# A change to a kernel

A Trainium2 kernel in raw Bass. Each change is traced through the code before it is run; then its result is given, and at the end why.

## The inputs

From the reference program:

~~~python
kernel_name = 'mk_macaron_d2_jaxref_r4_a55e92'
~~~

The reference program's inputs, by name, type and shape:

~~~text
L0_attn_x: float32 [8, 1024, 256]
L0_attn_W_qkv: float32 [256, 768]
L0_attn_W_o: float32 [256, 256]
L0_ffn_W_r: float32 [256, 256]
L0_ffn_W_k: float32 [256, 256]
L0_ffn_W_v: float32 [256, 256]
L0_ffn_mu_r: float32 [256]
L0_ffn_mu_k: float32 [256]
L1_attn_Wq: float32 [256, 256]
L1_attn_Wk: float32 [256, 256]
L1_attn_Wv: float32 [256, 256]
L1_attn_Wo: float32 [256, 256]
L1_ffn_W: float32 [256, 256]
L1_ffn_Wp: float32 [64, 256]
L1_ffn_bp: float32 [64]
L1_ffn_sim: float32 [64, 4]
L1_ffn_temp: float32 [1]
L1_ffn_Wd0: float32 [1, 256]
L1_ffn_Wu0: float32 [256, 1]
L1_ffn_Wd1: float32 [2, 256]
L1_ffn_Wu1: float32 [256, 2]
L1_ffn_Wd2: float32 [4, 256]
L1_ffn_Wu2: float32 [256, 4]
L1_ffn_Wd3: float32 [8, 256]
L1_ffn_Wu3: float32 [256, 8]
~~~

## The kernel

This version passes the check below. Parts that the changes do not touch are left out, as marked.

~~~python
import math
from contextlib import ExitStack
import numpy as np
import concourse.bass as bass
from concourse import mybir
F32 = mybir.dt.float32
F32R = mybir.dt.float32r
I32 = mybir.dt.int32
BF16 = mybir.dt.bfloat16
ALU = mybir.AluOpType
ACT = mybir.ActivationFunctionType
AX = mybir.AxisListType.X
P = 128
B, T, D = 8, 1024, 256
NB = B
H, DK = 16, 16
NT = T // P
KT = D // P
NP2 = NT // 2
CH = 512
NC = T // CH
G = 4
NG = H // G
HP = 32
PROJ = 64
RANKS = (1, 2, 4, 8)
NR = sum(RANKS)
NE = len(RANKS)
RW = PROJ + NR + NE
RS = 96
EPS = 1e-5
MASKED = -1e30
LOWEST = -3e38
PAD = 8
TERMS = 4
MROW = TERMS * DK
SROWS = MROW + 2
VP = DK + 1
VW = H * VP
NPX = 4
NSLOT = 5
ND = 6
def rope_table():
    inv = (1.0 / np.float32(10000.0) ** (np.arange(0, DK, 2, dtype=np.float32) / np.float32(DK))).astype(np.float32)
    freqs = np.outer(np.arange(T, dtype=np.float32), inv).astype(np.float32)
    emb = np.concatenate([freqs, freqs], -1)
    cos, sin = np.cos(emb), np.sin(emb)
    table = np.stack([cos[:, 0::2].T, cos[:, 1::2].T, -sin[:, 0::2].T, sin[:, 1::2].T], axis=1).astype(np.float32)
    return np.ascontiguousarray(table.reshape(DK // 2, 4, NC, CH).transpose(0, 2, 1, 3))
def macaron(nc, a, out):
    ctx = ExitStack()
    with ctx:
        def sb(name, shape, dt=F32):
            return ctx.enter_context(nc.sbuf_tensor(name, shape, dt))
        def sem(name):
            return ctx.enter_context(nc.semaphore(name))
# ... lines 57 to 69 left out
        mask01 = sb("mask01", [P, P])
# ... lines 71 to 98 left out
        KB = 256
        arena = sb("arena", [P, 93 * KB // 2])
        def ar(at, *shape):
            n = math.prod(shape)
            at = int(at * KB)
            v = arena[:, at:at + n]
            names = "abcd"[:len(shape)]
            return v.rearrange(f"p ({' '.join(names)}) -> p {' '.join(names)}", **dict(zip(names[1:], shape[1:]))) if len(shape) > 1 else v
# ... lines 107 to 115 left out
        scm = ar(27, G, CH)
# ... lines 117 to 146 left out
        bank = [ctx.enter_context(nc.psum_tensor(f"bank{i}", [P, 2 * CH], F32)) for i in range(4)]
        def ps(i, n=1):
            return bank[i // 2][:, (i % 2) * CH:(i % 2) * CH + n * CH]
# ... lines 150 to 159 left out
        q_d = nc.dram_tensor("q_halves", (NB * 4 * P, T), F32).ap()
        k_d = nc.dram_tensor("k_halves", (NB * 4 * P, T), F32).ap()
        v_d = nc.dram_tensor("v_rows", (NB * T, VW), F32).ap()
        y_d = nc.dram_tensor("y_rows", (NB * T, D), F32).ap()
        x_d = nc.dram_tensor("x_rows", (NB * T, D), F32).ap()
        zero_d = nc.inline_tensor(np.zeros((2, 2 * T), np.float32), name="zero_rows").ap()
        WDVE = ((0, wr0), (1, wk0), (2, wv0), (3, wq1), (4, wk1))
        WACT = ((5, wv1), (6, wf1), (7, wo1))
        with nc.allow_non_contiguous_dma(reason="small weights, once"), nc.Block() as block:
# ... lines 169 to 172 left out
                def load_raw(m):
                    sp.dma_start(raw[:, m], raws[m].rearrange("(k p) c -> p k c", p=P)).then_inc(w_raw[m], 16)
                def load_x(c):
                    sp.dma_start(x[:, 4 * c:4 * c + 4],
                                 a["L0_attn_x"][0].rearrange("(t p) c -> p t c", p=P)[:, 4 * c:4 * c + 4]).then_inc(w_x[c], 16)
# ... lines 178 to 190 left out
            def _(pool):
# ... lines 192 to 198 left out
                def select(t, op, fill, base, pattern, cm):
                    return nc.gpsimd.affine_select(out=t, in_=t, compare_op=op, fill=fill, base=base,
                                                   pattern=pattern, channel_multiplier=cm)
# ... lines 202 to 204 left out
                select(maskneg[:, CH - P:CH], ALU.is_ge, MASKED, 0, [[-1, P]], 1).then_inc(w_pool, 1)
                select(mask01[:], ALU.is_ge, 0.0, 0, [[1, P]], -1).then_inc(w_pool, 1)
                select(hmask[:], ALU.is_ge, 0.0, 0, [[-DK, H // KT]], 1).then_inc(w_pool, 1)
                pool.wait_ge(w_pool, 9)
# ... lines 209 to 227 left out
                def turn(m, dst):
                    pe.wait_ge(w_raw[m], 16)
                    for k in range(KT):
                        for o in range(KT):
                            last = nc.tensor.transpose(dst[:, k * D + o * P:k * D + (o + 1) * P], raw[:, m, o, k * P:(k + 1) * P],
                                                       ident[:])
                    last.then_inc(w_tr, 1)
# ... lines 235 to 281 left out
            def _(dve):
# ... lines 283 to 285 left out
                nc.vector.tensor_scalar(rsim[0:PROJ, 4, 1:2], rsim[0:PROJ, 1, 0:1], math.log(1.0 / 0.01), None,
                                        ALU.min).then_inc(w_temp, 1)
                nc.vector.tensor_tensor(rsim[0:PROJ, 3], rsim[0:PROJ, 0], rsim[0:PROJ, 0], ALU.mult).then_inc(w_sq, 1)
                dve.wait_ge(w_pool, 5)
                nc.vector.tensor_scalar(rbp[0:PROJ, :], ones[0:PROJ, :], rsim[0:PROJ, 2, 0:1], None, ALU.mult).then_inc(w_rbp, 1)
                def place(m, w):
                    dve.wait_ge(w_tr, m + 1)
                    if m in (3, 4):
                        for k in range(KT):
                            last = nc.vector.tensor_copy(w[:, k].rearrange("p (o i h) -> p o i h", o=2, i=DK // 2),
                                                         ps(m)[:, k * D:(k + 1) * D].rearrange("p (h i o) -> p o i h", o=2, i=DK // 2))
                    else:
                        last = nc.vector.tensor_copy(w[:].rearrange("p k c -> p (k c)"), ps(m))
                    last.then_inc(w_cp, 1)
# ... lines 300 to 302 left out
                dve.wait_ge(w_mem, 2)
                nc.vector.tensor_copy(rawu[:, :, :, 0:NR], rawu1[:, :, 0:NR].unsqueeze(2).broadcast_to([P, KT, 4, NR])).then_inc(w_rep, 1)
                place(*WDVE[2])
                dve.wait_ge(w_sum, 1)
# ... lines 307 to 317 left out
                nc.vector.scalar_tensor_tensor(out=rsim[0:PROJ, 6], in0=rsim[0:PROJ, 0], scalar=rsim[0:PROJ, 4, 0:1],
                                               in1=rsim[0:PROJ, 5], op0=ALU.mult, op1=ALU.mult).then_inc(w_sim, 1)
                dve.wait_ge(w_mean, KT)
                for k in range(KT):
# ... lines 322 to 347 left out
        NTU = len(tunits)
# ... lines 349 to 359 left out
        NSU = len(sunits)
        NU = NTU * NG
        DIAG = [u for u, (c, kb, hp) in enumerate(tunits) if kb >= 4 * c]
        LEAD = 30
        FT = 120
        F_AT = [(FT * b + 4, FT * b + 26) for b in range(NB)]
        SX = 129
        S_END = SX + NU * NB + 8
        CORE_TICKS = {}
        STEPS = [1, 1, 1, 1, 1, 1, 0, 1, 1, 1, 1, 0, 1, 1, 1, 1, 1, 0, 0, 1, 1, 1, 1, 0, 0, 0, 1, 1, 0, 1, 0, 2, 2, 1, 0, 1, 1, 1, 1, 1, 1, 0, 1, 1, 1, 1, 0, 1, 1, 0, 1, 1, 1, 1, 1, 1, 1, 0, 1, 1, 1, 1, 1, 0, 1, 1, 0, 1, 1, 1, 1, 0, 1, 1, 1, 1, 0, 1, 0, 1, 1, 1, 1, 1, 1, 1, 0, 0, 2, 1, 1, 1, 1, 1, 1, 1, 0, 1, 1, 1, 1, 0, 1, 1, 0, 1, 1, 0, 0, 1, 1, 1, 1, 1, 1, 1, 0, 1, 1, 1]
# ... lines 370 to 372 left out
        G_AT = [FT * (b + 3) + 0 for b in range(NB - 2)] + [1014, 1134]
        G_AT = [(at, at + 3) for at in G_AT]
        NTICK = G_AT[-1][1] + 30
        score_at = {}
        max_tr_at = {}
        FIRST = 4
        USES = [0, 2, 2, 2, 1, 2, 1, 2, 0, 2, 2, 3, 1, 1, 1, 2, 1, 2, 1, 2, 1, 2, 1, 2, 1, 2, 2, 2, 0, 2, 1, 2, 0, 2, 0, 3, 2, 2, 1, 2, 1, 2, 1, 2, 1, 2, 2, 2, 0, 2, 1, 2, 1, 2, 1, 2, 1, 2, 1, 2, 2, 2, 0, 2, 1, 2, 1, 2, 1, 2, 1, 2, 1, 2, 1, 2, 1, 2, 1, 2, 1, 2, 1, 2, 1, 2, 2, 2, 1, 1, 2, 2, 0, 2, 1, 2]
# ... lines 380 to 393 left out
        def width(c, kb):
            return CH - max(0, kb - 4 * c) * P
        def slot(g, hp):
            return (2 * g + hp) % NSLOT
        def loads(g, hp):
            return (2 * g + hp) // NSLOT + 1
        def tokens(dram, b, c):
            return dram[b * T + c * CH:b * T + (c + 1) * CH].rearrange("(t p) c -> p t c", p=P)
        x_all = a["L0_attn_x"].rearrange("b t c -> (b t) c")
        out_all = out.rearrange("b t c -> (b t) c")
        def idle(n):
            for _ in range(n):
                yield
        if True:
            with nc.Block() as block:
                ftab = {}
                rtab = {}
                def f_take(*key):
                    n = len(ftab)
                    ftab[key] = n
                    if n >= 3:
                        nc.tensor.wait_ge(f_free[n % 3], n // 3)
                    return ps(5 + n % 3)
                def f_bank(*key):
                    return ps(5 + ftab[key] % 3)
                def f_filled(eng, *key):
                    eng.wait_ge(s["f_full"], ftab[key] + 1)
                def f_freed(*key):
                    return f_free[ftab[key] % 3]
                def f_gone(eng, *key):
                    eng.wait_ge(f_free[ftab[key] % 3], ftab[key] // 3 + 1)
                def r_take(*key):
                    n = len(rtab)
                    rtab[key] = n
                    if n >= 2:
                        nc.tensor.wait_ge(s["r_used"], n - 1)
                    return ps(3 + n % 2)
                def r_bank(*key):
                    return ps(3 + rtab[key] % 2)
                def r_filled(eng, *key):
                    eng.wait_ge(s["r_full"], rtab[key] + 1)
                def xv(q):
                    return xnT[q][:, :, PAD:PAD + CH] if q < NC else xnTG[q - NC]
                def xq(q):
                    return x[:, 4 * q:4 * q + 4] if q < NC else xt[:, q - NC]
# ... lines 439 to 458 left out
                def ln_pe(q, b, n, src):
                    yield from idle(3)
                    nc.tensor.wait_ge(s["xn"][q], 4 * norms(q, b, n) + 4)
                    for k in range(KT):
                        bk = f_take(q, b, "xT", n, k)
                        for t in range(4):
                            last = nc.tensor.transpose(bk[:, t * P:(t + 1) * P], src[:, t, k * P:(k + 1) * P], ident[:])
                        last.then_inc(s["f_full"], 1)
                    yield
                    yield
                def norms(q, b, n):
                    return 5 * b + n if q < NC else b
                def xT_ready(eng, q, b, n):
                    for k in range(KT):
                        f_gone(eng, q, b, "xT", n, k)
# ... lines 474 to 476 left out
                    def gate(h):
                        nc.tensor.wait_ge(s["mix"][c], 8 * b + 4 * f + 2)
                        bk = f_take(c, b, "k", f, h)
                        for m in range(KT):
                            for k in range(KT):
                                last = mm(bk[:, m * D:(m + 1) * D], wk0[:, k, m * P:(m + 1) * P], xmA[:, h, k], start=k == 0,
                                          stop=k == KT - 1)
                        last.then_inc(s["f_full"], 1)
                    def recept(p):
                        nc.tensor.wait_ge(s["mix"][c], 8 * b + 4 * f + 4)
                        bk = f_take(c, b, "r", f, p)
                        for i in range(2):
                            for k in range(KT):
                                last = mm(bk[:, i * D:(i + 1) * D], xmB[:, p, k, i * P:(i + 1) * P], wr0[:, k], start=k == 0,
                                          stop=k == KT - 1)
                        last.then_inc(s["f_full"], 1)
                    def project(p):
                        nc.tensor.wait_ge(s["kact"][c], 4 * b + 2 * f + p + 1)
                        bk = f_take(c, b, "o", f, p)
                        for i in range(2):
                            for k in range(KT):
                                last = mm(bk[:, i * D:(i + 1) * D], kact[:, p, k, i * P:(i + 1) * P], wv0[:, k], start=k == 0,
                                          stop=k == KT - 1)
                        last.then_inc(s["f_full"], 1)
# ... lines 501 to 513 left out
                def lin_pe(c, b):
# ... lines 515 to 537 left out
                    def scores(j, half):
                        for k in range(KT):
                            f_gone(nc.tensor, c, b, "khT", k)
                        nc.tensor.wait_ge(s["qbd"][c], 8 * b + 2 * j + 2)
                        bks = [f_take(c, b, "sc", j, 2 * half + i) for i in range(2)]
                        for k in range(KT):
                            for i in range(2):
                                rows = slice(HP * (2 * half + i), HP * (2 * half + i + 1))
                                last = mm(bks[i][:, k * D:(k + 1) * D], khT[rows, k, j * P:(j + 1) * P], qbd[rows, j % 2, k],
                                          start=k == 0, stop=k == KT - 1, skip_group_check=True)
                                if k == KT - 1:
                                    last.then_inc(s["f_full"], 1)
                    def state(j):
                        if 4 * c + j == NT - 1:
                            return
                        nc.tensor.wait_ge(s["vs"][c], 4 * b + j + 1)
                        bk = f_take(c, b, "st", j)
                        for k in range(KT):
                            last = mm(bk[:, k * P:(k + 1) * P], kh[:, j, k * P:(k + 1) * P],
                                      vlin[:, j, 4 * k:4 * k + 4].rearrange("p q (s d) -> p q s d", d=DK)[:, :, 0:3:2], start=True, stop=True)
                        last.then_inc(s["f_full"], 1)
                    def outputs(j):
                        t = 4 * c + j
                        if t == 1:
                            f_gone(nc.tensor, 0, b, "st", 0)
                        elif t:
                            nc.tensor.wait_ge(s["st"], 6 * b + t - 1)
                        nc.tensor.wait_ge(s["vs"][c], 4 * b + j + 1)
                        for i in range(2):
                            f_gone(nc.tensor, c, b, "sc", j, i)
                        nc.tensor.wait_ge(s["sel"][c], 8 * b + 2 * j + 2)
                        bk = f_take(c, b, "y", j)
                        if t:
                            for k in range(KT):
                                mm(bk[:, k * P:(k + 1) * P], ssb[:, (t - 1) % 2, k], qT[:, k, j * P:(j + 1) * P], start=k == 0,
                                   stop=False, skip_group_check=True)
                        vrow = vlin[:, j].rearrange("p q d -> p (q d)")
                        for k in range(KT):
                            for o in range(2):
                                for r in range(G):
                                    at = 3 * DK * (4 * k + r) + DK * o
                                    last = mm(bk[HP * r:HP * (r + 1), k * P:(k + 1) * P], vrow[:, at:at + HP],
                                              scm[:, r, (2 * k + o) * P:(2 * k + o + 1) * P], start=t == 0 and k == 0 and o == 0,
                                              stop=o == 1, skip_group_check=True, tile_position=(0, HP * r))
                        last.then_inc(s["f_full"], 1)
                    def project(p):
                        for j in (2 * p, 2 * p + 1):
                            f_gone(nc.tensor, c, b, "y", j)
                        bk = f_take(c, b, "lo", p)
                        for i in range(2):
                            for k in range(KT):
                                last = mm(bk[:, i * D:(i + 1) * D], yT[:, k, (2 * p + i) * P:(2 * p + i + 1) * P], wo0[:, k],
                                          start=k == 0, stop=k == KT - 1)
                        last.then_inc(s["f_full"], 1)
# ... lines 592 to 622 left out
                    nc.tensor.transpose(bk[:, 0:P], dg[:, e].rearrange("p t r -> p (t r)"), ident[:]).then_inc(s["f_full"], 1)
# ... lines 624 to 640 left out
                    def heads(w, qk, m):
                        bk = f_take(c, b, "qk", qk, m)
                        for k in range(KT):
                            last = mm(bk, w[:, k, m * P:(m + 1) * P], xn[:, k], start=k == 0, stop=k == KT - 1)
                        last.then_inc(s["f_full"], 1)
# ... lines 646 to 660 left out
                def front_pe(c, b):
                    yield from ffn_pe(c, b, 0)
                    yield from lin_pe(c, b)
                    yield from ffn_pe(c, b, 1)
                    yield from exp_pe(c, b, 3)
                    yield from qkv_pe(c, b)
# ... lines 667 to 690 left out
                def score(g, i):
                    h, blocks = sunits[i]
                    b_ = slot(g, h // 2)
                    nc.tensor.wait_ge(stack_in[b_], 16 * ND * loads(g, h // 2))
                    bk = r_take("s", g, i)
                    for qb, k0, n, col in blocks:
                        last = mm(bk[:, col:col + n], stq[b_][:, h % 2, qb * P:(qb + 1) * P], stk[b_][:, h % 2, k0:k0 + n],
                                  start=True, stop=True)
                    last.then_inc(s["r_full"], 1)
# ... lines 700 to 750 left out
                def _(pe):
                    weave(core_pe, front_pe, tail_pe)
                def ln_dve(q, b, n, dst, ready):
# ... lines 754 to 764 left out
                    for t in range(4):
                        nc.vector.tensor_scalar(dst[:, t], xs[:, t], mv[:, q, t, 0:1], rstd[:, q, t:t + 1], ALU.subtract,
                                                ALU.mult).then_inc(s["xn"][q], 1)
                    yield
                    yield
                    yield
                def updated(q, b, n):
                    nc.vector.wait_ge(s["xu"][q], 4 * b + n)
                def ffn_dve(c, b, f):
                    def ready():
                        if f:
                            for p in range(2):
                                f_gone(nc.vector, c, b, "lo", p)
                        elif b:
                            nc.vector.wait_ge(s["xin"][c], 16 * b)
                        else:
                            nc.vector.wait_ge(w_x[c], 16)
# ... lines 782 to 791 left out
                    for p in range(2):
# ... lines 793 to 795 left out
                        nc.vector.scalar_tensor_tensor(out=tv, in0=tv, scalar=1.0, in1=f_bank(c, b, "o", f, p), op0=ALU.add,
                                                       op1=ALU.mult).then_inc(f_freed(c, b, "o", f, p), 1)
                        f_gone(nc.vector, c, b, "o", f, p)
                        xs = xq(c)[:, 2 * p:2 * p + 2]
# ... lines 800 to 802 left out
                def rsqrt(y, v, tmp, done, count):
                    end = count + NEWTON - 1
                    def then(ins):
                        nonlocal count
                        count += 1
                        ins.then_inc(done, 1)
                        nc.vector.wait_ge(done, count)
                    then(nc.vector.tensor_scalar(tmp.bitcast(I32), v.bitcast(I32), 1, None, ALU.logical_shift_right))
                    then(nc.vector.tensor_scalar(y.bitcast(I32), tmp.bitcast(I32), -1.0, float(0x5f3759df), ALU.mult, ALU.add))
                    for _ in range(3):
                        then(nc.vector.scalar_tensor_tensor(out=tmp, in0=y, scalar=-0.5, in1=y, op0=ALU.mult, op1=ALU.mult))
                        then(nc.vector.tensor_tensor(tmp, tmp, v, ALU.mult))
                        then(nc.vector.scalar_tensor_tensor(out=y, in0=tmp, scalar=1.5, in1=y, op0=ALU.add, op1=ALU.mult))
                    assert count == end
                NEWTON = 12
                def lin_dve(c, b):
                    yield from ln_dve(c, b, 1, xns, lambda: updated(c, b, 2))
                    yield from idle(4)
                    for j in range(4):
                        nc.vector.wait_ge(s["ksq"][c], 4 * b + j + 1)
                        nc.vector.reduce_sum(kvar[:, j], ksq[:, j % 2].rearrange("p (h d) -> p h d", h=H), AX).then_inc(s["kvar"][c], 1)
                        yield
                    nc.vector.wait_ge(s["kvar"][c], 4 * b + 4)
                    kvf, krf, ktf = (v[:].rearrange("p t h -> p (t h)") for v in (kvar, krs, ktmp))
                    nc.vector.tensor_scalar(kvf, kvf, EPS, None, ALU.add).then_inc(s["newton"][c], 1)
                    nc.vector.wait_ge(s["newton"][c], NEWTON * b + 1)
                    rsqrt(krf, kvf, ktf, s["newton"][c], NEWTON * b + 1)
                    yield
                    def masked(j):
                        if c == 0 and j == 0 and b >= 3:
                            for o in range(NC):
                                nc.vector.wait_ge(s["xout"][o], 16 * (b - 2))
                        elif c == 0 and j == 0 and b:
                            nc.vector.wait_ge(s["qkout"][1], 64 * b)
                        for i in range(2):
                            f_filled(nc.vector, c, b, "sc", j, i)
                            nc.vector.tensor_tensor(scm[:, i].rearrange("p (j c) -> p j c", j=G),
                                                    f_bank(c, b, "sc", j, i).rearrange("p (j c) -> p j c", j=G),
                                                    mask01[:].unsqueeze(1).broadcast_to([P, G, P]), ALU.mult).then_inc(
                                                        f_freed(c, b, "sc", j, i), 1)
                    def state(j):
                        t = 4 * c + j
                        if t == NT - 1:
                            return
                        f_filled(nc.vector, c, b, "st", j)
                        if t >= 2:
                            nc.vector.wait_ge(s["st"], 6 * b + t - 1)
                        nc.vector.tensor_tensor(smask if t else ssb[:, 0],
                                                f_bank(c, b, "st", j)[:, 0:D].rearrange("p (k c) -> p k c", k=KT),
                                                bdmask[:].rearrange("p h d -> p (h d)").unsqueeze(1).broadcast_to([P, KT, P]),
                                                ALU.mult).then_inc(f_freed(c, b, "st", j), 1)
                    def added(p):
                        f_filled(nc.vector, c, b, "lo", p)
                        xs = xq(c)[:, 2 * p:2 * p + 2]
                        nc.vector.tensor_tensor(xs, xs, f_bank(c, b, "lo", p).rearrange("p (t c) -> p t c", t=2), ALU.add).then_inc(
                            f_freed(c, b, "lo", p), 1)
                    for j in range(4):
                        if j == 3:
                            added(0)
                        yield
                        masked(j)
                        yield
                        state(j)
                        yield
                    yield from idle(3)
                    added(1)
                    yield
                def exp_dve(q, b, n, ready):
                    e = 1 if q == 3 else 0
                    step = 17 * b
                    def then(ins, wait=True):
                        nonlocal step
                        step += 1
                        ins.then_inc(s["es"][q], 1)
                        if wait:
                            nc.vector.wait_ge(s["es"][q], step)
                    def row(i):
                        return wide[:, e, i].rearrange("p (t e) -> p t e", t=4)
                    def one(i):
                        return narrow[:, e, i]
                    def over(v):
                        return v.unsqueeze(2).broadcast_to([P, 4, NE])
                    yield from ln_dve(q, b, n, xns if q < NC else xnsG[q - NC], ready)
                    yield
                    f_filled(nc.vector, q, b, "rt")
                    rt = f_bank(q, b, "rt")[:, 0:4 * RS].rearrange("p (t c) -> p t c", t=4)
                    then(nc.vector.tensor_tensor(projb[e], rt[:, :, 0:PROJ], bpb[:].unsqueeze(1).broadcast_to([P, 4, PROJ]), ALU.add), False)
                    then(nc.vector.tensor_tensor(row(0), rt[:, :, PROJ + NR:RW], bsb[:].unsqueeze(1).broadcast_to([P, 4, NE]), ALU.add),
                         False)
                    nc.vector.tensor_copy(dg[:, e, :, 0:NR], rt[:, :, PROJ:PROJ + NR]).then_inc(f_freed(q, b, "rt"), 1)
                    yield
                    yield
# ... lines 895 to 920 left out
                    for p in range(2):
                        f_filled(nc.vector, q, b, "up", p)
                        xs = xq(q)[:, 2 * p:2 * p + 2]
                        nc.vector.scalar_tensor_tensor(out=xs, in0=f_bank(q, b, "up", p).rearrange("p (t c) -> p t c", t=2), scalar=0.5,
                                                       in1=xs, op0=ALU.mult, op1=ALU.add).then_inc(f_freed(q, b, "up", p), 1)
                        yield
                def both(eng, q, b, stage):
                    for p in range(2):
                        f_gone(eng, q, b, stage, p)
                def qkv_dve(c, b):
                    def ready():
                        both(nc.vector, c, b, "up")
                        both(nc.vector, 1, b, "lo")
                    yield from ln_dve(c, b, 4, xnsq, ready)
                    def rope(qk, m):
                        f_filled(nc.vector, c, b, "qk", qk, m)
                        src = f_bank(c, b, "qk", qk, m)
                        nc.vector.wait_ge(s[f"rope_in{c}"], 16 * b + 16)
                        nc.vector.tensor_tensor(ra[:, m], src, ropet[:, c, m], ALU.mult).then_inc(s["rab"][c], 1)
                        nc.vector.tensor_tensor(rb[:, 1 - m], src, ropet[:, c, 3 - m], ALU.mult).then_inc(f_freed(c, b, "qk", qk, m), 1)
                    def low(qk):
                        nc.vector.wait_ge(s["rhi"][c], 2 * b + qk + 1)
                        if qk:
                            nc.vector.wait_ge(s["qkout"][c], 64 * b + 32)
                        elif c:
                            nc.vector.wait_ge(s["qkout"][0], 64 * b + 64)
                        nc.vector.tensor_tensor(rlo.bitcast(F32R), ra, rhi, ALU.subtract).then_inc(s["rlo"][c], 1)
                    yield
# ... lines 949 to 964 left out
                def front_dve(c, b):
                    yield from ffn_dve(c, b, 0)
                    yield from lin_dve(c, b)
                    yield from ffn_dve(c, b, 1)
                    yield from exp_dve(c, b, 3, lambda: updated(c, b, 4))
                    yield from qkv_dve(c, b)
                def tail_dve(q, b):
                    c = q - NC
                    yield from idle(7)
                    for p in range(2):
                        nc.vector.wait_ge(s["gx"][c], 16 * b + 16)
                        f_filled(nc.vector, q, b, "so", p)
                        xs = xq(q)[:, 2 * p:2 * p + 2]
                        nc.vector.tensor_tensor(xs, xs, f_bank(q, b, "so", p).rearrange("p (t c) -> p t c", t=2), ALU.add).then_inc(
                            f_freed(q, b, "so", p), 1)
                        yield
                    yield from exp_dve(q, b, 0, lambda: both(nc.vector, q, b, "so"))
                    yield
                def negate(g):
                    r_filled(nc.vector, "m", g)
                    mt = r_bank("m", g)[0:G * NT, 0:P]
                    if g >= 2:
                        nc.vector.wait_ge(max_in[g % 2], 64 * (g // 2))
                    nc.vector.tensor_scalar(mhi[:, g % 2], mt, -1.0, None, ALU.mult).then_inc(s["m_hl"], 1)
                    nc.vector.wait_ge(s["m_hl"], g + 1)
                    nc.vector.scalar_tensor_tensor(out=mlo[:, g % 2], in0=mt, scalar=-1.0, in1=mhi[:, g % 2].bitcast(F32),
                                                   op0=ALU.mult, op1=ALU.subtract).then_inc(s["r_used"], 1)
                def finish(g, c):
                    yu = NC * g + c
                    yt = r_bank("y", g, c).rearrange("p (b j r) -> p b j r", b=4, j=G)
                    r_filled(nc.vector, "y", g, c)
                    nc.vector.reciprocal(yrec[:, c], yt[:, :, :, DK]).then_inc(s["y_rec"], 1)
                    nc.vector.wait_ge(s["y_rec"], yu + 1)
                    if g:
                        nc.vector.wait_ge(s["y_out"][c], 16 * g)
                    nc.vector.tensor_tensor(yst[:, c].rearrange("p b (j d) -> p b j d", j=G), yt[:, :, :, 0:DK],
                                            yrec[:, c].unsqueeze(3).broadcast_to([P, 4, G, DK]), ALU.mult).then_inc(s["r_used"], 1)
                def core_dve(t, part):
                    if (t, part) in score_at:
# ... lines 1004 to 1025 left out
                def _(dve):
                    weave(core_dve, front_dve, tail_dve, 1)
                def ln_act(q, b, n):
                    yield from idle(4)
                    for k in range(KT):
                        f_filled(nc.scalar, q, b, "xT", n, k)
                        nc.scalar.copy(xv(q)[:, k], f_bank(q, b, "xT", n, k)).then_inc(f_freed(q, b, "xT", n, k), 1)
                    yield
                def ffn_act(c, b, f):
# ... lines 1035 to 1048 left out
                    def relu(h):
                        f_filled(nc.scalar, c, b, "k", f, h)
                        nc.scalar.activation(kact[:, h].rearrange("p m t -> p (m t)"), f_bank(c, b, "k", f, h),
                                             ACT.Relu).then_inc(f_freed(c, b, "k", f, h), 1)
                    def square(h):
                        v = kact[:, h].rearrange("p m t -> p (m t)")
                        f_gone(nc.scalar, c, b, "k", f, h)
                        nc.scalar.activation(v, v, ACT.Square).then_inc(s["kact"][c], 1)
                    def gate(p):
                        f_filled(nc.scalar, c, b, "r", f, p)
                        nc.scalar.activation(th[:, p].rearrange("p t c -> p (t c)"), f_bank(c, b, "r", f, p), ACT.Tanh,
                                             scale=0.5).then_inc(f_freed(c, b, "r", f, p), 1)
                    relu(0)
                    yield
# ... lines 1063 to 1072 left out
                def lin_act(c, b):
                    yield from ln_act(c, b, 1)
                    yield
                    for m in range(KT):
                        if c:
                            f_filled(nc.scalar, 0, b, "y", 3)
                        f_filled(nc.scalar, c, b, "q", m)
                        nc.scalar.copy(qT[:, m], f_bank(c, b, "q", m)).then_inc(f_freed(c, b, "q", m), 1)
                        yield
                    for j in range(4):
                        if j >= 2:
                            nc.scalar.wait_ge(s["kvar"][c], 4 * b + j - 1)
                        elif c:
                            nc.scalar.wait_ge(s["kvar"][0], 4 * b + 4)
                        if c == 0 and j == 0:
                            nc.scalar.wait_ge(s["lz"], b + 1)
                        f_filled(nc.scalar, c, b, "kv", j)
                        bk = f_bank(c, b, "kv", j)
                        nc.scalar.activation(ksq[:, j % 2], bk[:, 0:D], ACT.Square, scale=DK ** -0.5).then_inc(s["ksq"][c], 1)
                        nc.scalar.copy(kh[:, j], bk[:, 0:D])
                        nc.scalar.copy(vlin[:, j].rearrange("p q (s d) -> p q s d", d=DK)[:, :, 0:3:2],
                                       bk[:, D:2 * D].rearrange("p (q s d) -> p q s d", s=2, d=DK)).then_inc(f_freed(c, b, "kv", j), 1)
                        yield
                    for k in range(KT):
                        f_filled(nc.scalar, c, b, "khT", k)
                        nc.scalar.copy(khT[:, k], f_bank(c, b, "khT", k)).then_inc(f_freed(c, b, "khT", k), 1)
                        yield
                    def raw(j):
                        if c == 0 and j == 0 and b >= 3:
                            for o in range(NC):
                                nc.scalar.wait_ge(s["xout"][o], 16 * (b - 2))
                        elif c == 0 and j == 0 and b:
                            nc.scalar.wait_ge(s["qkout"][1], 64 * b)
                        for i in (2, 3):
                            f_filled(nc.scalar, c, b, "sc", j, i)
                            nc.scalar.copy(scm[:, i], f_bank(c, b, "sc", j, i)).then_inc(f_freed(c, b, "sc", j, i), 1)
                    def heads_out(j):
                        f_filled(nc.scalar, c, b, "y", j)
                        nc.scalar.copy(yT[:, :, j * P:(j + 1) * P],
                                       f_bank(c, b, "y", j)[:, 0:D].rearrange("p (k c) -> p k c", k=KT)).then_inc(f_freed(c, b, "y", j), 1)
                    for j in range(4):
                        yield
                        if j:
                            heads_out(j - 1)
                        yield
                        raw(j)
                        yield
                    yield
                    heads_out(3)
                    yield
                    yield
                    yield
                def exp_act(q, b, n):
                    e = 1 if q == 3 else 0
                    yield from ln_act(q, b, n)
# ... lines 1128 to 1137 left out
                    for t in range(4):
                        last = nc.scalar.activation(dgT[e][:, t], f_bank(q, b, "dgT")[:, 0:P], ACT.Copy, scale=tmask[:, t:t + 1])
                    last.then_inc(f_freed(q, b, "dgT"), 1)
                    yield
                    yield from idle(3)
                def qkv_act(c, b):
                    yield from ln_act(c, b, 4)
                    yield from idle(3)
                    def rows(p):
                        if p == 0:
                            nc.scalar.wait_ge(s["vone"][0], b + 1)
                            if c:
                                nc.scalar.wait_ge(s["vout"][0], 16 * b + 16)
                        f_filled(nc.scalar, c, b, "v1", p)
                        nc.scalar.copy(vst[:, 2 * p:2 * p + 2, :, 0:DK],
                                       f_bank(c, b, "v1", p).rearrange("p (t h d) -> p t h d", t=2, h=H)).then_inc(f_freed(c, b, "v1", p), 1)
                    def high(qk):
                        nc.scalar.wait_ge(s["rr"][c], 2 * b + qk + 1)
                        if qk:
                            nc.scalar.wait_ge(s["qkout"][c], 64 * b + 32)
                        elif c:
                            nc.scalar.wait_ge(s["qkout"][0], 64 * b + 64)
                        nc.scalar.copy(rhi.bitcast(F32R), ra).then_inc(s["rhi"][c], 1)
                    rows(0)
# ... lines 1162 to 1169 left out
                def front_act(c, b):
                    yield from ffn_act(c, b, 0)
                    yield from lin_act(c, b)
                    yield from ffn_act(c, b, 1)
                    yield from exp_act(c, b, 3)
                    yield from qkv_act(c, b)
                def tail_act(q, b):
                    c = q - NC
                    yield from idle(5)
                    for k in range(KT):
                        f_filled(nc.scalar, q, b, "yT", k)
                        nc.scalar.copy(yT1[c][:, k], f_bank(q, b, "yT", k)).then_inc(f_freed(q, b, "yT", k), 1)
                    yield
                    yield from idle(3)
                    yield from exp_act(q, b, 0)
                    yield
# ... lines 1186 to 1203 left out
                def _(act):
                    weave(core_act, front_act, tail_act)
                def ln_pool(q, b, n):
                    yield
                    nc.gpsimd.wait_ge(s["ln"][q], 8 * norms(q, b, n) + 8)
                    nc.gpsimd.tensor_scalar(varep[:, q], mv[:, q, :, 1], EPS, None, ALU.add).then_inc(s["rs"][q], 1)
                    nc.gpsimd.wait_ge(s["rs"][q], 2 * norms(q, b, n) + 1)
                    nc.gpsimd.tensor_tensor(rstd[:, q], varep[:, q], mhalf[:], ALU.pow).then_inc(s["rs"][q], 1)
                    yield
                    yield from idle(3)
                def ffn_pool(c, b, f):
                    yield from ln_pool(c, b, 2 * f)
                    xT_ready(nc.gpsimd, c, b, 2 * f)
                    if b and f == 0 and c == 0:
                        nc.gpsimd.wait_ge(s["vout"][1], 16 * b)
                    if c:
                        nc.gpsimd.wait_ge(s["carry"], 2 * b + f + 1)
                    for k in range(KT):
                        nc.gpsimd.tensor_scalar(xmB[:, :, k], xnT[c][:, k, PAD - 1:PAD - 1 + CH].rearrange("p (h t) -> p h t", h=2),
                                                mu[:, 1, 1, k:k + 1], zcol[:], ALU.mult, ALU.add).then_inc(s["mixr"][c], 1)
                    yield
                    yield from idle(8)
                def lin_pool(c, b):
                    yield from ln_pool(c, b, 1)
                    if c == 0:
                        nc.gpsimd.memset(vlin[:, :, :, DK:2 * DK], 0.0).then_inc(s["lz"], 1)
                    yield from idle(7)
                    def spread_heads(j):
                        if c == 0 and j == 0 and b >= 3:
                            f_filled(nc.gpsimd, 3, b - 3, "up", 1)
                        if j == 0:
                            for m in range(KT):
                                f_gone(nc.gpsimd, c, b, "q", m)
                        if j >= 2:
                            f_filled(nc.gpsimd, c, b, "sc", j - 2, 3)
                        for o in range(2):
                            nc.gpsimd.tensor_scalar(qbd[:, j % 2, :, o], qT[:, :, j * P:(j + 1) * P], pmask[:, o:o + 1], zcol[:],
                                                    ALU.mult, ALU.add).then_inc(s["qbd"][c], 1)
                    def scaled(j):
                        if j == 0:
                            nc.gpsimd.wait_ge(s["newton"][c], NEWTON * b + NEWTON)
                        f_gone(nc.gpsimd, c, b, "kv", j)
                        v = vlin[:, j].rearrange("p q (s d) -> p q s d", d=DK)[:, :, 0:3:2]
                        nc.gpsimd.tensor_tensor(v, v, krs[:, j].rearrange("p (q s) -> p q s", s=2).unsqueeze(3).broadcast_to([P, H // 2, 2, DK]),
                                                ALU.mult).then_inc(s["vs"][c], 1)
                    def select(j):
                        for i in (2, 3):
                            f_gone(nc.gpsimd, c, b, "sc", j, i)
                            v = scm[:, i].rearrange("p (j c) -> p j c", j=G)
                            nc.gpsimd.affine_select(out=v, in_=v, compare_op=ALU.is_ge, fill=0.0, base=0, pattern=[[0, G], [1, P]],
                                                    channel_multiplier=-1).then_inc(s["sel"][c], 1)
                    def state(j):
                        t = 4 * c + j
                        if t == 0 or t == NT - 1:
                            return
                        f_gone(nc.gpsimd, c, b, "st", j)
                        if t >= 2:
                            nc.gpsimd.wait_ge(s["st"], 6 * b + t - 1)
                            f_filled(nc.gpsimd, (t - 1) // 4, b, "y", (t - 1) % 4)
                        else:
                            f_gone(nc.gpsimd, 0, b, "st", 0)
                        nc.gpsimd.tensor_tensor(ssb[:, t % 2], ssb[:, (t - 1) % 2], smask, ALU.add).then_inc(s["st"], 1)
                    spread_heads(0)
                    yield
                    spread_heads(1)
                    yield
                    for j in range(4):
                        if j == 0:
# ... lines 1272 to 1281 left out
                def exp_pool(q, b, n):
                    e = 1 if q == 3 else 0
                    yield from ln_pool(q, b, n)
                    yield from idle(4)
                    nc.gpsimd.wait_ge(s["es"][q], 17 * b + 3)
                    nc.gpsimd.tensor_scalar(narrow[:, e, 0], narrow[:, e, 0], 1e-24, None, ALU.max).then_inc(s["ep"][q], 1)
                    nc.gpsimd.wait_ge(s["ep"][q], 2 * b + 1)
                    nc.gpsimd.tensor_tensor(narrow[:, e, 1], narrow[:, e, 0], mhalf[:], ALU.pow).then_inc(s["ep"][q], 1)
                    yield
                    yield from idle(8)
# ... lines 1292 to 1299 left out
                    def add(qk):
                        nc.gpsimd.wait_ge(s["rab"][c], 4 * b + 2 * qk + 2)
                        for m in range(KT):
                            f_gone(nc.gpsimd, c, b, "qk", qk, m)
                        nc.gpsimd.tensor_tensor(ra, ra, rb, ALU.add).then_inc(s["rr"][c], 1)
# ... lines 1305 to 1310 left out
                def front_pool(c, b):
                    yield from ffn_pool(c, b, 0)
                    yield from lin_pool(c, b)
                    yield from ffn_pool(c, b, 1)
                    yield from exp_pool(c, b, 3)
                    yield from qkv_pool(c, b)
                def tail_pool(q, b):
                    yield from idle(9)
                    yield from exp_pool(q, b, 0)
                    yield
                ROWS = [(stq[i], 0.0) for i in range(2, NSLOT)] + [(stk[i], 1.0) for i in range(3, NSLOT)]
                def core_pool(t, part):
                    if part == 0 and t >= 20 and t % 5 == 0 and t // 5 - 4 < len(ROWS):
                        i = t // 5 - 4
                        st, v = ROWS[i]
                        nc.gpsimd.memset(st.bitcast(F32), v).then_inc(s["rows"], 1)
                    u = t - SX - 1
                    if part == 0 and 0 <= u < NU * NB and u % NTU in DIAG:
                        nc.gpsimd.wait_ge(s["exp_done"], 2 * u + 2)
                        v = pexp[:, u % NPX, :, 0:P]
                        nc.gpsimd.affine_select(out=v, in_=v, compare_op=ALU.is_ge, fill=0.0, base=0, pattern=[[0, 2], [1, P]],
                                                channel_multiplier=-1).then_inc(s["causal"], 1)
                @block.gpsimd
                def _(pool):
                    weave(core_pool, front_pool, tail_pool)
                def batch_rows(dram, b):
                    return dram[b * 4 * P:(b + 1) * 4 * P]
                def stack_load(g, hp):
                    b, h = g // NG, G * (g % NG) + 2 * hp
                    b_ = slot(g, hp)
                    nc.sync.dma_start(stq[b_][MROW:SROWS].bitcast(F32).rearrange("p h t -> p (h t)"), zero_d).then_inc(stack_in[b_], 16)
                    qr, kr = (batch_rows(d, b).rearrange("(x h) t -> x (h t)", h=H)[:, T * h:T * (h + 2)] for d in (q_d, k_d))
                    for st, r, src in ((stq[b_], 0, qr[0:2 * DK]), (stk[b_], 0, kr[0:2 * DK]), (stq[b_], 2, qr[0:2 * DK]),
                                       (stk[b_], 2, kr[DK:2 * DK]), (stk[b_], 3, kr[0:DK])):
                        nc.sync.dma_start(st[DK * r:DK * r + src.shape[0]].bitcast(F32).rearrange("p h t -> p (h t)"), src).then_inc(
                            stack_in[b_], 16)
# ... lines 1347 to 1352 left out
                def core_sp(t, part):
# ... lines 1354 to 1368 left out
                    for g, hp in load_at.get(t, ()):
                        n = 2 * g + hp
                        b = g // NG
                        for o in range(NC):
                            sp.wait_ge(s["qkout"][o], 64 * b + 64)
                        if n >= NSLOT:
                            old = (n - NSLOT) // 2
# ... lines 1376 to 1388 left out
                def front_sp(c, b):
                    sp = nc.sync
                    yield from idle(52)
                    if c == 0:
# ... lines 1393 to 1395 left out
                        for o in range(NC):
                            sp.dma_start(ropet[:, o].rearrange("p a t -> p (a t)"),
                                         rope_d[:, o].rearrange("i a t -> i (a t)").unsqueeze(1).broadcast_to([DK // 2, H, 4 * CH])).then_inc(
                                s[f"rope_in{o}"], 16)
                        yield from idle(7)
# ... lines 1401 to 1410 left out
                    def halves(dram, qk):
                        cs = slice(c * CH, (c + 1) * CH)
                        v = batch_rows(dram, b).rearrange("(s o r) t -> s r o t", s=2, o=2)
                        sp.wait_ge(s["rhi"][c], 2 * b + qk + 1)
                        sp.dma_start(v[0][:, :, cs], rhi).then_inc(s["qkout"][c], 16)
                        sp.wait_ge(s["rlo"][c], 2 * b + qk + 1)
                        sp.dma_start(v[1][:, :, cs], rlo).then_inc(s["qkout"][c], 16)
                    halves(q_d, 0)
                    both(sp, c, b, "v1")
# ... lines 1420 to 1423 left out
                def tail_sp(q, b):
                    c = q - NC
                    sp = nc.sync
                    for o in range(NC):
                        sp.wait_ge(s["qkout"][o], 64 * min(b + 3, NB))
                    sp.wait_ge(s["y_out"][c], 16 * NG * (b + 1))
                    if b:
                        for o in range(NC):
                            sp.wait_ge(s["xout"][o], 16 * b)
                    sp.dma_start(yG[c], tokens(y_d, b, c)).then_inc(s["gy"][c], 16)
                    yield
# ... lines 1435 to 1438 left out
                    both(sp, q, b, "up")
                    sp.dma_start(tokens(out_all, b, c), xt[:, c]).then_inc(s["xout"][c], 16)
                    yield
                @block.sync
                def _(sp):
                    weave(core_sp, front_sp, tail_sp)
                    for c in range(NC):
                        sp.wait_ge(s["xout"][c], 16 * NB)
_INS = (["L0_attn_x", "L0_attn_W_qkv", "L0_attn_W_o", "L0_ffn_W_r", "L0_ffn_W_k", "L0_ffn_W_v", "L0_ffn_mu_r",
         "L0_ffn_mu_k", "L1_attn_Wq", "L1_attn_Wk", "L1_attn_Wv", "L1_attn_Wo", "L1_ffn_W", "L1_ffn_Wp", "L1_ffn_bp",
         "L1_ffn_sim", "L1_ffn_temp"] + [f"L1_ffn_W{k}{e}" for e in range(NE) for k in "du"])
def kernel(**inputs):
# ... lines 1451 to 1454 left out
    for name in _INS:
        arr = np.ascontiguousarray(inputs[name])
        arrays[f"in_{name}"] = arr
        aps[name] = nc.dram_tensor(f"in_{name}", arr.shape, mybir.dt.from_np(arr.dtype), kind="ExternalInput").ap()
    out = nc.dram_tensor("out_0", (B, T, D), F32, kind="ExternalOutput").ap()
# ... lines 1460 to 1463 left out
~~~

## The check

Each version is built for the chip and then run in the instruction-level simulator with its race detector on. The run must end, and the outputs must be finite and agree with the reference within bounds. A version can fail by a data race, a semaphore race, a deadlock, NaN or inf, wrong values, a read of memory that it has not written, or a refusal by the build. The simulator fills memory that was never written with NaN and refuses most reads of bytes that still belong to an earlier tile.

## Change 1, to the kernel above

~~~diff
--- before.py
+++ after.py
@@ -565,7 +565,7 @@
                         nc.tensor.wait_ge(s["vs"][c], 4 * b + j + 1)
                         for i in range(2):
                             f_gone(nc.tensor, c, b, "sc", j, i)
-                        nc.tensor.wait_ge(s["sel"][c], 8 * b + 2 * j + 2)
+                        nc.tensor.wait_ge(s["sel"][c], 16 * b + 4 * j + 4)
                         bk = f_take(c, b, "y", j)
                         if t:
                             for k in range(KT):
@@ -1103,7 +1103,7 @@
                                 nc.scalar.wait_ge(s["xout"][o], 16 * (b - 2))
                         elif c == 0 and j == 0 and b:
                             nc.scalar.wait_ge(s["qkout"][1], 64 * b)
-                        for i in (2, 3):
+                        for i in range(0, 4):
                             f_filled(nc.scalar, c, b, "sc", j, i)
                             nc.scalar.copy(scm[:, i], f_bank(c, b, "sc", j, i)).then_inc(f_freed(c, b, "sc", j, i), 1)
                     def heads_out(j):
@@ -1247,7 +1247,7 @@
                         nc.gpsimd.tensor_tensor(v, v, krs[:, j].rearrange("p (q s) -> p q s", s=2).unsqueeze(3).broadcast_to([P, H // 2, 2, DK]),
                                                 ALU.mult).then_inc(s["vs"][c], 1)
                     def select(j):
-                        for i in (2, 3):
+                        for i in range(0, 4):
                             f_gone(nc.gpsimd, c, b, "sc", j, i)
                             v = scm[:, i].rearrange("p (j c) -> p j c", j=G)
                             nc.gpsimd.affine_select(out=v, in_=v, compare_op=ALU.is_ge, fill=0.0, base=0, pattern=[[0, G], [1, P]],
~~~

### Trace

1. The diff, hunk by hunk.
 - Hunk 1, `outputs(j)` on the tensor queue: the wait on `s["sel"][c]` goes from `8 * b + 2 * j + 2` to `16 * b + 4 * j + 4`.
 - Hunk 2, `raw(j)` on the scalar queue: `for i in (2, 3)` becomes `range(0, 4)`. It touches `scm[:, 0..3]`, the "sc" banks and `f_freed` of i = 0, 1.
 - Hunk 3, `select(j)` on gpsimd: the same range. It touches `scm[:, 0..3]` and adds two increments of `s["sel"][c]` per j.

2. Count of `sel`. Select now increments 4 per j. With j = 0..3 per batch that is 16 per (c, b). For b=0, j=0 the wait is 4; for b=3, j=2 it is 48+8+4 = 60 = 3*16+3*4; for b=7, j=3 it is 128, the total. The wait and the increments agree. The printed lines show no other use of `s["sel"]`.

3. Who else handles sc i = 0, 1? `masked(j)` in `lin_dve` is not in the diff. It still runs `for i in range(2)`: `f_filled(nc.vector, c, b, "sc", j, i)`, then `tensor_tensor(scm[:, i] ..., f_bank(...) , mask01 ..., ALU.mult).then_inc(f_freed(c, b, "sc", j, i), 1)`. It is called in the printed loop `for j in range(4): ... masked(j)`. So for i = 0 and 1 both the vector and the scalar queue now read the same PSUM bank and write the same `scm[:, i]`.

4. Does anything order the two? The scalar side waits `s["f_full"] >= ftab[key] + 1`, and the vector side waits the same value. Neither waits on the other's `f_freed`. At c=0, b=0, j=0 both start once the PE has filled bank n for i = 0. Scalar writes the raw scores to `scm[:, 0]` and vector writes the masked scores to `scm[:, 0]`: write against write, unordered. Both also read `ps(5 + n % 3)` across 128 partitions. The Trainium skill's PSUM page states that two different engines on one bank and quadrant at once collide, reads against reads included.

5. Could some earlier wait separate them? The scalar queue before `raw(0)` copies khT, which the PE needs before "sc"; that lets both engines through only to the same point. The vector queue before `masked(0)` ends with rsqrt and then yields; its previous waits are on `newton` and `kvar`. `weave` is left out, but it is called once per engine and the printed code gives no cross-engine wait in it. No order between the two writes is visible.

6. Effect on `f_free`. `f_gone` waits `f_free[n % 3] >= n // 3 + 1`, and `f_take` waits `n // 3`; each take is meant to be freed once. Now sc i = 0, 1 free twice. For each j two extra increments arrive, on the slots of those two banks. Suppose n = 30 is the take for i = 0: its slot 0 expects 11, but the two engines bring it to 12. From then on `f_take` of n = 33 (wait 11) passes after only one of the two reads, so the PE may overwrite a bank that the other engine is still reading. Later takes of that slot pass before any release: n = 36 waits 12, already met.

7. Is this a semaphore race as well? A wait for 11 on `f_free[0]` can be met by the increment of either scalar or vector, since these are unordered. `f_gone(nc.gpsimd, c, b, "sc", j, 0)` in select waits for the same value, and either engine's increment meets it. Select may then rewrite `scm[:, 0]` in place while the other engine writes it. That is a semaphore fault and a data fault born at the same instruction pair.

8. Does it hang? Extra increments only loosen waits of the `>=` kind; the `sel` count is exact. The extra `f_filled` waits on scalar ask for banks which the PE fills without needing scalar's i = 0, 1 copies. No cycle shows.

9. Operands: a scalar copy of fp32 PSUM into SBUF, and `affine_select` on SBUF `scm` by gpsimd, are the forms already used for i = 2, 3. `scm = ar(27, G, CH)` with G = 4 holds indices 0..3. Build and bounds are closed.

10. Values, were the order lucky: select zeroes the same triangle that `mask01` zeroes, so the data would often still be right. The fault therefore is one of ordering rather than of arithmetic.

11. Weighing. The first meeting is at c=0, b=0, j=0, i=0: scalar and vector both read the bank and both write `scm[:, 0]` behind one `f_full` value, with nothing between them. This is present on every schedule. The double increment of `f_free` comes just after, since it lands only when these instructions complete. The forecast is a failure by a data race, with the semaphore race the nearest alternative.

Verdict before the run: it fails with a data race (chance of passing: 3 in 100).

### Result

The version failed with a data race.

~~~text
PsumBankConflict: PSUM bank conflict (core 0): Activation READ(bank3) and the earlier DVE READ(bank3) both use PSUM bank 7, partitions 0-31, and nothing orders them: the earlier instruction is DVE instruction #91 and engine Activation is only synchronized with DVE instructions through #74.
Prior Instruction I-17654 : DVE TensorTensor wait:S[f_full]>=21 out=[dt.float32@arena_set+6912:[[11904, 128], [1, 512]]] in=[dt.float32@bank3_set+512:[[1024, 128], [1, 512]], dt.float32@mask01_set:[[128, 128], [0, 4], [1, 128]]] op=AluOpType.mult  update:S[f_free2]++1
Current Instruction I-25686 : ACT TensorCopy wait:S[f_full]>=21 out=[dt.float32@arena_set+6912:[[11904, 128], [1, 512]]] in=[dt.float32@bank3_set+512:[[1024, 128], [1, 512]]]  update:S[f_free2]++1
~~~

## Trying a fix

Steps 3 and 4 found it. The message's `f_full>=21` wait is shared by DVE `TensorTensor` and ACT `TensorCopy`; both read bank 7, write arena offset 6912 = 27 * 256, and increment `f_free2`. The repair must leave the scalar copy as sole consumer, so `masked(j)` loses its i = 0, 1 loop.

~~~diff
--- before.py
+++ after.py
@@ -835,10 +835,4 @@
                         elif c == 0 and j == 0 and b:
                             nc.vector.wait_ge(s["qkout"][1], 64 * b)
-                        for i in range(2):
-                            f_filled(nc.vector, c, b, "sc", j, i)
-                            nc.vector.tensor_tensor(scm[:, i].rearrange("p (j c) -> p j c", j=G),
-                                                    f_bank(c, b, "sc", j, i).rearrange("p (j c) -> p j c", j=G),
-                                                    mask01[:].unsqueeze(1).broadcast_to([P, G, P]), ALU.mult).then_inc(
-                                                        f_freed(c, b, "sc", j, i), 1)
                     def state(j):
                         t = 4 * c + j
~~~

Each "sc" bank then has one reader and one `f_free` increment, and `select(j)` masks all four slices before `outputs(j)` passes its count of four per j. The waits at the head of `masked(j)` stay. `heads_out(j - 1)` guards the reuse of `scm`. The risk is a deadlock: banks of i = 0, 1 are now freed only when the scalar queue reaches `raw(j)`, and the order in the left-out weave decides that. Chance of passing: 72 in 100.

The patched version passed the check.

The run confirms that the scalar queue can take over i = 0, 1 with the counts of four selects per j, and that the feared deadlock does not occur in the simulator; the patched version was not run on a chip. The patch cures the fault and keeps the whole change. What remains of `masked(j)` is its waits, and no printed line reads `mask01` any more, apart from the `select` that builds it.

## Why change 1 failed

The rule is the checker's: two engines may not use one PSUM bank on the same partitions unless something orders them, reads included. The PSUM page of the Trainium skill agrees. By that page, if the two reads overlap in time on a chip, the run ends with an error status and the colliding reads mostly return wrong data.

Before the change, the split of i protected these lines: 0 and 1 on DVE, 2 and 3 on ACT, so each take of a bank had a single reader and a single release.

The trace in hindsight. Steps 3 and 4 decided it, and they hold. Step 6 supposes n = 30 for i = 0; the message shows n = 20, so `f_free2` expects 7 and would reach 8. Its arithmetic holds for the supposed number. Step 5 partly rested on the left-out `weave`; the message settles that doubt, since ACT was synchronized with DVE only through #74 and the read is #91. The second fault, the double release in steps 6 and 7, follows from the code but was not run to its own report; the patched version lacks it, because only ACT now increments for these banks. The passing run also supports steps 2 and 9 in the simulator: the `sel` counts and the widened operands were accepted.

To carry over. When a loop range on one engine is widened to take over another engine's share, check that the old owner's reads, writes and release increments for those indices are gone. Two engines may read one PSUM bank if something orders them, and each take must be released as many times as the waits on it count, here once.
